# A change to a kernel

A Trainium2 kernel in raw Bass. Each change is traced through the code before it is run; then its result is given, and at the end why.

## The inputs

From the reference program:

~~~python
kernel_name = 'mk_adaln_attn_ffn_d1_seqx_r4_589c89'
~~~

The reference program's inputs, by name, type and shape:

~~~text
x: float32 [8, 512, 256]
fside_16xSxS_0: float32 [16, 512, 512]
cond_64: float32 [8, 64]
mask_BxS_bk0: bool [8, 512]
L0_cond_g_in: float32 [256]
L0_cond_null_attn_bias: float32 [16]
L0_cond_Wq: float32 [256, 1024]
L0_cond_Wkv: float32 [256, 128]
L0_cond_Wo: float32 [1024, 256]
L0_cond_g_out: float32 [256]
L0_attn_Wq: float32 [256, 256]
L0_attn_bq: float32 [256]
L0_attn_Wdown: float32 [256, 64]
L0_attn_bdown: float32 [64]
L0_attn_Wup: float32 [64, 512]
L0_attn_bup: float32 [512]
L0_attn_Wout: float32 [256, 256]
L0_attn_bout: float32 [256]
L0_cond2_wt: float32 [8, 256]
L0_cond2_wg: float32 [8, 64]
L0_cond2_w_gate: float32 [8, 256, 128]
L0_cond2_w_up: float32 [8, 256, 128]
L0_cond2_w_down: float32 [8, 128, 256]
L0_cond2_sw_gate: float32 [256, 256]
L0_cond2_sw_up: float32 [256, 256]
L0_cond2_sw_down: float32 [256, 256]
L0_ffn_in_proj_w: float32 [768, 256]
L0_ffn_in_proj_b: float32 [768]
L0_ffn_out_proj_w: float32 [256, 256]
L0_ffn_out_proj_b: float32 [256]
L0_ffn_ln1_g: float32 [256]
L0_ffn_ln1_b: float32 [256]
L0_ffn_ln2_g: float32 [256]
L0_ffn_ln2_b: float32 [256]
L0_ffn_w_group: float32 [256, 4]
L0_ffn_b_group: float32 [4]
L0_ffn_w_expert: float32 [4, 256, 2]
L0_ffn_b_expert: float32 [4, 2]
L0_ffn_w1: float32 [8, 256, 512]
L0_ffn_b1: float32 [8, 512]
L0_ffn_w2: float32 [8, 512, 256]
L0_ffn_b2: float32 [8, 256]
~~~

## The kernel

This version passes the check below. Parts that the changes do not touch are left out, as marked.

~~~python
from contextlib import ExitStack
import numpy as np
import concourse.bass as bass
from concourse import mybir
F32 = mybir.dt.float32
F32R = mybir.dt.float32r
I32 = mybir.dt.int32
U8 = mybir.dt.uint8
BF16 = mybir.dt.bfloat16
ALU = mybir.AluOpType
ACT = mybir.ActivationFunctionType
AX = mybir.AxisListType.X
P = 128
NB = 8
S = 512
NT = 4
D = 256
H = 16
DH = 64
NN = NB * NT
# ... lines 21 to 24 left out
LOTS = ([(0, t) for t in range(4)], [(1, t) for t in range(1, 4)] + [(3, 3)], [(2, 2), (2, 3)])
E8, M = 8, 128
NS_E = 2 * NN + E8
F = 512
# ... lines 29 to 41 left out
        self.idle, self.over, self.count, self.landed = {True: [], False: []}, set(), {}, []
# ... lines 43 to 50 left out
    def did(self, name, *key):
        step = 16 if name[:2] in ("d_", "i_") else 1
        if not self.real:
            if name not in self.sem:
                self.begin(name)
            i = self.sem[name][0]
            self.count[i] += step
            assert key not in self.value[name], (name, key)
            self.value[name][key] = self.count[i]
        return self.sem[name][1], step
# ... lines 61 to 70 left out
    def wait_ge(self, *conds):
        if not self.c.real:
            return
        want = {}
        flat = list(conds)
        while flat:
            x = flat.pop(0)
            if isinstance(x, list):
                flat = x + flat
            elif x is not None:
                i, sem = self.c.sem[x[0]]
                v = self.c.value[x[0]][x[1:]]
                if v > max(self.seen.get(i, 0), want.get(i, (0, 0))[0]):
                    want[i] = (v, sem)
        for i, (v, sem) in want.items():
            self.e.wait_ge(sem, v)
            self.seen[i] = v
class Cell:
    def __init__(self, ap, *over):
        self.ap, self.over = ap, list(over)
class Use:
    def __init__(self, i, cell):
        self.i, self.ap, self.room = i, cell.ap, cell.over
class Ring:
    def __init__(self, cells):
        self.cells = [c if isinstance(c, Cell) else Cell(c) for c in cells]
        self.n, self.taken = 0, {}
    def take(self, key, *over):
        if key not in self.taken:
            i = self.n % len(self.cells)
            self.n += 1
            self.taken[key] = Use(i, self.cells[i])
            self.cells[i].over = list(over)
        return self.taken[key]
    def of(self, key):
        return self.taken[key] if key in self.taken else Use(0, self.cells[0])
class Arena:
    def __init__(self, nc, start, end):
        self.nc, self.start, self.pos, self.end = nc, start, start, end
    def __call__(self, name, shape, dt=F32):
        size = int(np.prod(shape[1:])) * mybir.dt.size(dt)
        at = (self.pos + 31) // 32 * 32
        self.pos = at + size
        assert self.pos <= self.end, (name, self.pos, self.end)
        return self.nc.alloc_sbuf_tensor_at(name, list(shape), dt, offset=at)
# ... lines 116 to 118 left out
    def __call__(self, name, shape, dt=F32):
# ... lines 120 to 124 left out
def at(name, *key):
    return (name, *key)
def merge(*streams):
    done, out = [0] * len(streams), []
    total = max(n for _, n in streams)
    for k in range(1, total + 1):
        for i, (g, n) in enumerate(streams):
            while done[i] < n * k // total:
                done[i] += 1
                out += next(g, [])
    for g, _ in streams:
        for x in g:
            out += x
    return out
def weave(*streams):
# ... lines 140 to 148 left out
    rest = [x for g, _ in streams for part in g for x in part]
    if rest:
        yield rest
def cols(t):
    return t[tuple(slice(None) for _ in t.shape)]
# ... lines 154 to 168 left out
def head_steps(b):
# ... lines 170 to 183 left out
    def back(t):
# ... lines 185 to 187 left out
    for i in range(NT + 2):
        parts = []
# ... lines 190 to 196 left out
def order_one():
    out = [("ln_x", 0), ("norm_x", 0), ("fold_key",), ("turn_x", 0, 0), ("turn_x", 0, 1), ("keys", 0), ("vals", 0),
           ("fold_value",), ("queries", 0, 0)]
    half = H // 2
# ... lines 201 to 244 left out
    sb, top = Arena(nc, k.base, k.split), Arena(nc, k.split, k.hi)
# ... lines 246 to 257 left out
    k.bias = top("bias", [P, H, 1280])
# ... lines 259 to 294 left out
    k.ob.cells[0].over = [at("nvwo_mm", 0)]
    k.ob.cells[1].over = [at("d_zx", 0), at("d_ze", 0)]
# ... lines 297 to 300 left out
        cell.over = [at("wn1", 0), at("wn1", 1)]
    for step, *key in k.order1 + k.tail1:
        if step in ("hs", "hv"):
# ... lines 304 to 315 left out
    ins, did = k.ins, k.c.did
# ... lines 317 to 344 left out
    ins, did = k.ins, k.c.did
# ... lines 346 to 369 left out
def tensor_one(k, pe, w, order):
    did, ident = k.c.did, k.ident
# ... lines 372 to 429 left out
                          start=False, stop=True, tile_position=(DH * j, 0)).then_inc(*did("S", b, p, t, j))
# ... lines 431 to 524 left out
    did = k.c.did
# ... lines 526 to 575 left out
                dv.tensor_tensor_reduce(pb.ap[:, j, SEG[t]:SEG[t] + n], rS.of(("S", b, p, t, j)).ap[:, 0:n],
                                        k.bias[:, h, CAUSAL[t]:CAUSAL[t + 1]], -1.0, sn.ap[:, t, h:h + 1], ALU.add, ALU.min,
                                        ms.ap[:, 0, j, t:t + 1]).then_inc(*did("ttr", b, p, t, j))
# ... lines 579 to 587 left out
            dv.tensor_tensor(o.ap[:, :], rM.of(("values", b, p)).ap, r.ap[:, :], ALU.mult).then_inc(*did("oc", b, p))
# ... lines 589 to 616 left out
            dv.tensor_tensor(q.ap[:, :], rM.of(("q2", b, t)).ap[:, 0:D], k.bq[:, :], ALU.add).then_inc(*did("q2b", b, t))
        elif step in ("hs", "hv"):
# ... lines 619 to 651 left out
    did = k.c.did
# ... lines 653 to 692 left out
def scalar_one(k, ac, w, order):
    did = k.c.did
    rM, rS = k.rM, k.rS
    for step, *key in order:
# ... lines 697 to 701 left out
        elif step == "norm_x":
            b, n = key[0], k.lnx[0]
            w.wait_ge(at("lnx_nm", b))
            for t in range(NT):
                ac.activation(k.xin[:, t, :], k.xin[:, t, :], ACT.Identity, bias=k.nmr[:, t:t + 1],
                              scale=n["rs"][:, t:t + 1]).then_inc(*did("norm_x", b, t))
# ... lines 708 to 747 left out
        elif step == "turn_p":
# ... lines 749 to 751 left out
            kt, n = LOTS[lot][0][0], [4, 3, 2][lot] * P
# ... lines 753 to 787 left out
    did = k.c.did
# ... lines 789 to 810 left out
        elif step in ("hs", "hv"):
# ... lines 812 to 851 left out
def setup_two(k, nc, ins):
    sb, low = Arena(nc, k.split, k.hi), Arena(nc, k.base + 17 * 1024, k.split)
    k.tail = order_tail(k.tail1)
    k.order2 = order_two()
    k.yd = nc.dram_tensor("y_scratch", [NN, P, D], F32).ap()
# ... lines 857 to 860 left out
    k.before = sb("ew_before", [P, E8, E8])
# ... lines 862 to 883 left out
    k.kk = Ring([low(f"e_kk{i}", [P, 2, 2, M]) for i in range(3)])
# ... lines 885 to 887 left out
    k.bank = [Cell(k.ps[:, i, :]) for i in range(8)]
    k.rR, k.rL, k.rG = Ring(k.bank[0:1]), Ring(k.bank[2:3]), Ring([k.bank[1], k.bank[3]])
    k.rU, k.rD = Ring([k.bank[5], k.bank[6]]), Ring(k.bank[0:1])
# ... lines 891 to 898 stand in the diff
    k.mg1 = at_("mw_g1", [P, D])
    k.mb1 = at_("mw_b1", [P, D])
    k.mx = at_("m_x", [P, NT, D])
    k.end2 = at_.pos
def slot_tiles(sb, tag, n):
    ns = n + 7
    return dict(cum=[sb(f"{tag}_cum{i}", [P, n, E8]) for i in range(2)], more=sb(tag + "_more", [P, E8, n]),
                nt=sb(tag + "_nt", [P, E8]), first=sb(tag + "_first", [P, E8]), te=sb(tag + "_te", [P, ns]),
                pos=sb(tag + "_pos", [P, n]), tmp=sb(tag + "_tmp", [P, ns, E8]))
def pairs_of(j):
    return slice(2 * j * P, 2 * (j + 1) * P)
def sync_two(k, sp, w, order):
    did = k.c.did
    for step, *key in order:
        if step == "r_last":
            b = NB - 1
            w.wait_ge([at(f"d_x1_{t % 2}", b, t) for t in range(NT)])
            sp.dma_start(k.ex1[:, b * NT:NN, :], k.x1d[b * NT:NN].rearrange("t p d -> p t d")).then_inc(*did(f"d_ex1_{b}", 0))
        elif step == "shared":
            i = key[0]
            if i >= 3 and i % 2 == 1:
                b = (i - 3) // 2
                w.wait_ge(at("sh_y", b, 1))
                sp.dma_start(k.yd[b * NT:(b + 1) * NT].rearrange("t p d -> p t d"), cols(k.yb.of(b).ap)).then_inc(*did(f"d_yd{b % 2}", b))
        elif step == "expert":
            j = key[0]
            def fetch(n):
# ... lines 926 to 937 left out
def tensor_two(k, pe, w, order):
    did, ident = k.c.did, k.ident
# ... lines 940 to 1048 left out
def slots_rank(k, dv, w, tag, ring, n, thr, before):
    did, z = k.c.did, k.slots[tag]
    cum, more, nt, first = z["cum"], z["more"], z["nt"], z["first"]
# ... lines 1052 to 1077 left out
def slots_place(k, dv, w, tag, n, oh, posi, tei, iota):
    did, z, ns = k.c.did, k.slots[tag], n + 7
    exc, nt, first, te, pos, tmp = z["exc"], z["nt"], z["first"], z["te"], z["pos"], z["tmp"]
# ... lines 1081 to 1098 left out
def vector_two(k, dv, w, order):
    did = k.c.did
    for step, *key in order:
# ... lines 1102 to 1107 left out
        elif step in ("r_soft", "r_rank", "r_cnt", "r_oh"):
            route(k, dv, w, step, key[0])
        elif step == "gate":
# ... lines 1111 to 1113 left out
            col = lambda i: k.esm[:, i, n0:n1]
# ... lines 1115 to 1161 left out
def route(k, dv, w, step, g):
    did = k.c.did
    n0, n1 = g * GT, (g + 1) * GT
    lv, gv = k.lg[:, n0:n1, :], k.gt[:, n0:n1, :]
    col = lambda i: k.esm[:, i, n0:n1]
# ... lines 1167 to 1199 left out
def scalar_two(k, ac, w, order):
    did, ins = k.c.did, k.ins
    def load(name, i, dst, src):
        ac.dma_start(dst, src).then_inc(*did("d_" + name, i))
    for step, *key in order:
# ... lines 1205 to 1227 left out
        elif step == "r_turn":
            b = key[0]
            for c in range(2):
                w.wait_ge(at("e_tr", b, c))
                ac.activation(k.exT[:, b, c, :], k.rR.of(("turn", b, c)).ap, ACT.Copy).then_inc(*did("e_xT", b, c))
        elif step == "r_score":
# ... lines 1234 to 1236 left out
            ac.activation(l.ap[:, :], k.rR.of(("score", b)).ap[0:E8, :], ACT.Identity, bias=k.cs[:, b:b + 1], scale=0.5).then_inc(*did("e_lgT", b))
        elif step == "r_soft":
# ... lines 1239 to 1241 left out
            ac.activation(lv, lv, ACT.Exp).then_inc(*did("r_exp", g))
        elif step == "shared":
            i = key[0]
            if i < 2 * NB:
                l = k.lk.take(i, at("sh_ml", i))
                w.wait_ge(at("sh_mm", i), l.room)
                ac.activation(l.ap[:, 0, :], k.rG.of(("sh", i)).ap, ACT.Copy, scale=0.01).then_inc(*did("sh_lk", i))
            if i >= 3 and i % 2 == 1:
                b = (i - 3) // 2
                y = k.yb.take(b, at(f"d_yd{b % 2}", b))
                for v in range(2):
                    w.wait_ge(at("sh_d", b, v), y.room)
# ... lines 1254 to 1261 stand in the diff
            load("mw", 5, cols(k.mg1), row(ins["ln1_g"]))
            load("mw", 6, cols(k.mb1), row(ins["ln1_b"]))
            w.wait_ge(at("d_yd0", 0))
            load("m_x0", 0, cols(k.mx), k.yd[0:NT].rearrange("t p d -> p t d"))
        elif step == "expert":
            j = key[0]
            if j < NS_E // 2:
                t = k.esT.take(j, at("e_gu", j))
                w.wait_ge(at("e_sT_t", j), t.room)
                ac.activation(t.ap[:, :, :, :], k.rR.of(("e", j)).ap.rearrange("p (u c k) -> p u c k", u=2, c=2), ACT.Copy).then_inc(*did("e_sT", j))
            if 0 <= j - 1 < NS_E // 2:
# ... lines 1273 to 1276 left out
                ac.activation(q.ap[:, 0, :, :], m4[:, :, 0, :], ACT.Copy, scale=0.01).then_inc(*did("e_lk", n))
            if 0 <= j - 2 < NS_E // 2:
# ... lines 1279 to 1281 left out
                ac.activation(a.ap[:, :, :], k.rU.of(("e", n)).ap[:, 0:2 * P].rearrange("p (u k) -> p u k", u=2), ACT.Copy).then_inc(*did("e_aS", n))
def gpsimd_two(k, po, w, order):
    for step, *key in order:
        if step == "scatter":
            w.wait_ge(at("e_posi", 0), at("d_ze", 0))
            for n in range(NN):
# ... lines 1288 to 1449 stand in the diff
        if step == "p_turn":
            b, c = key
            m = k.qM.take(("turn", b, c), at("m_yT", b, c))
            w.wait_ge(at("m_ga", b, NT - 1, 1), m.room)
            for t in range(NT):
# ... lines 1455 to 1502 stand in the diff
            i.then_inc(*did("m_AV", b, g, kt))
        elif step == "m_back":
            b, g = key
            m = k.qM.take(("back", b, g), at("m_on", b, g))
            w.wait_ge(at("m_of", b, g), m.room)
            for t in range(NT):
                i = pe.transpose(m.ap[:, t * P:(t + 1) * P], k.of[:, t * P:(t + 1) * P], ident[:, :])
            i.then_inc(*did("m_ofT", b, g))
# ... lines 1511 to 1524 left out
def vector_three(k, dv, w, order):
    did = k.c.did
# ... lines 1527 to 1540 stand in the diff
                y = k.myg.of((b, t, u))
                w.wait_ge(at(f"i_mg{y.i}", b, t, u))
                w.wait_ge(at("m_ga", b, t, 0) if u else at("d_mx", b) if b else at("d_m_x0", 0))
                n = u * NN + b * NT + t
                dv.scalar_tensor_tensor(k.mx[:, t, :], y.ap[:, :], k.egate[:, n:n + 1], k.mx[:, t, :], ALU.mult, ALU.add).then_inc(*did("m_ga", b, t, u))
        elif step == "p_v":
            b, u = key
            m, v = k.qM.of(("v", b, u)), k.va.take(b, at("m_AV", b, 3, NT - 1))
            w.wait_ge(at("m_v", b, u), v.room)
            for i in range(2):
# ... lines 1551 to 1576 stand in the diff
            ot = k.ots.take(b, at("m_oTt", b, NT - 1))
            w.wait_ge(at("m_ofT", b, g))
# ... lines 1579 to 1582 left out
            dv.tensor_tensor(ot.ap[:, :, 4 * g:4 * g + 4, :], m4[:, :, :, 0:16],
                             k.rc[:, :, :].unsqueeze(3).broadcast_to([P, NT, G4, 16]), ALU.mult).then_inc(*did("m_on", b, g))
        elif step == "f_out":
            b, t = key
            z, n = k.zb.of((b, t)), k.lnm[0]
            w.wait_ge(at("m_wo", b, t), at("m_zb", b, t))
            dv.tensor_tensor(z.ap[:, :], k.qM.of(("fo", b, t)).ap[:, 0:D], z.ap[:, :], ALU.add).then_inc(*did("m_zs", b, t))
            w.wait_ge(at("m_zs", b, t))
# ... lines 1591 to 1623 stand in the diff
            w.wait_ge(at("m_oTt", b, t), q.room)
# ... lines 1625 to 1647 stand in the diff
            for u in range(2):
                y = k.myg.take((b, t, u), at("m_ga", b, t, u))
# ... lines 1650 to 1672 stand in the diff
            po.tensor_tensor(z.ap[:, :], z.ap[:, :], k.mb1[:, :], ALU.add).then_inc(*did("m_lb", b, t))
def order_four():
    out = [("h_load",)]
    for g in range(NB // GB):
# ... lines 1677 to 1695 left out
    sb = Spaces(*k.spare)
# ... lines 1697 to 1729 left out
def sync_four(k, sp, w, order):
    did = k.c.did
    for step, *key in order:
        if step == "h_load":
# ... lines 1734 to 1740 stand in the diff
        elif step == "h_expert":
            j = key[0]
            def fetch(n):
                x = k.hxs.of(n)
                w.wait_ge(at("i_hsc", NN - 1), x.room)
                sp.dma_start(x.ap[:, :], k.xsd[n * P:(n + 1) * P, :]).then_inc(*did(f"d_hxs{n % 4}", n))
# ... lines 1747 to 1751 left out
            if 0 <= j - 3 < NS_H:
                n = j - 3
                w.wait_ge(at("h_yb", n))
                sp.dma_start(k.ysd[n * P:(n + 1) * P, :], k.hys.of(n).ap[:, :]).then_inc(*did(f"d_hys{n % 3}", n))
        elif step == "h_norm":
            b = key[0]
            w.wait_ge(at("h_res", b, NT - 1))
            sp.dma_start(k.out[b].rearrange("(t p) d -> p t d", p=P), k.hxr[:, b * NT:(b + 1) * NT, :]).then_inc(*did("d_out", b))
    w.wait_ge(at("d_out", NB - 1))
def tensor_four(k, pe, w, order):
    did, ident = k.c.did, k.ident
# ... lines 1763 to 1833 left out
    did = k.c.did
# ... lines 1835 to 1880 left out
def gating(k, dv, w, g):
    did = k.c.did
    G, X, n = 4, 2, GT
    n0, n1 = g * GT, (g + 1) * GT
    l, s_, wv = k.hlg[:, n0:n1, :], k.hsm[:, :, n0:n1, :], k.cw[:, n0:n1, :]
    gl, xl = l[:, :, 0:4], l[:, :, 4:12].rearrange("p t (g x) -> p t g x", g=G)
    col = lambda i: s_[:, i, :, 0]
# ... lines 1888 to 1891 left out
    dv.tensor_copy(l, k.hT4.of(("back", g)).ap[:, 0:GT * 12].rearrange("p (t e) -> p t e", t=GT)).then_inc(*did("h_lgc", g))
# ... lines 1893 to 1933 left out
def scalar_four(k, ac, w, order):
    did, ins = k.c.did, k.ins
    def load(name, i, dst, src):
        ac.dma_start(dst, src).then_inc(*did("d_" + name, i))
# ... lines 1938 to 1985 left out
    did = k.c.did
# ... lines 1987 to 2003 left out
class Kernel:
    def __init__(self, nc, ctx, ins, out):
        self.nc, self.ins, self.out = nc, ins, out
        self.c = Counts(nc, ctx)
        self.fence = ctx.enter_context(nc.semaphore("fence"))
        self.ps = ctx.enter_context(nc.psum_tensor("ps", [P, 8, 512], F32))
        self.x1d = nc.dram_tensor("x1_scratch", [NN, P, D], F32).ap()
        self.x2d = nc.dram_tensor("x2_scratch", [NN, P, D], F32).ap()
        self.xsd = nc.dram_tensor("xs_scratch", [(NN + 7) * P, D], F32).ap()
        self.xed = nc.dram_tensor("xe_scratch", [(2 * NN + 8) * P, D], F32).ap()
        self.lo, self.hi = nc.sbuf_base, nc.sbuf_usable_end
        sb = Arena(nc, self.lo, self.hi)
        self.ident = sb("ident", [P, P])
# ... lines 2017 to 2019 left out
        self.base = sb.pos
# ... lines 2021 to 2108 left out
        for part in range(PARTS):
# ... lines 2110 to 2130 left out
def constants():
    before = np.tril(np.ones((8, 8), np.float32), -1)
    wide = lambda v: np.ascontiguousarray(np.broadcast_to(v.astype(np.float32), (P, v.size)))
    return {
        "c_upper": np.triu(np.ones((P, P), np.float32), 1),
        "c_thr": wide(np.arange(2 * NB * NT) * P),
        "c_iota": wide(np.arange(80)),
# ... lines 2138 to 2146 stand in the diff
        "null_bias": a["L0_cond_null_attn_bias"], "cond_wq": a["L0_cond_Wq"], "cond_wkv": a["L0_cond_Wkv"],
        "cond_wo": a["L0_cond_Wo"],
        "attn_wq": a["L0_attn_Wq"], "attn_bq": a["L0_attn_bq"], "attn_wdown": a["L0_attn_Wdown"],
        "attn_bdown": a["L0_attn_bdown"], "attn_wup": a["L0_attn_Wup"], "attn_bup": a["L0_attn_bup"],
        "attn_wout": a["L0_attn_Wout"], "attn_bout": a["L0_attn_bout"],
        "condT": np.ascontiguousarray(a["cond_64"].T),
# ... lines 2153 to 2160 stand in the diff
        "w_expert": a["L0_ffn_w_expert"], "b_expert": a["L0_ffn_b_expert"].reshape(8),
        "w1": a["L0_ffn_w1"], "b1": a["L0_ffn_b1"], "w2": a["L0_ffn_w2"], "b2": a["L0_ffn_b2"],
    }
    t.update(constants())
# ... lines 2165 to 2170 left out
    ins = {k: nc.dram_tensor("in_" + k, v.shape, mybir.dt.from_np(v.dtype), kind="ExternalInput").ap()
           for k, v in arrays.items()}
# ... lines 2173 to 2176 left out
~~~

## The check

Each version is built for the chip and then run in the instruction-level simulator with its race detector on. The run must end, and the outputs must be finite and agree with the reference within bounds. A version can fail by a data race, a semaphore race, a deadlock, NaN or inf, wrong values, a read of memory that it has not written, or a refusal by the build. The simulator fills memory that was never written with NaN and refuses most reads of bytes that still belong to an earlier tile.

## Change 1, to the kernel above

~~~diff
--- before.py
+++ after.py
@@ -891,8 +891,9 @@
     k.lgT = Ring([sb(f"e_lgT{i}", [E8, S]) for i in range(2)])
     k.cs = sb("e_cs", [E8, NB])
     at_ = Arena(nc, k.base, k.base + 17 * 1024)
-    k.mwi = at_("mw_wi", [P, 2, 3 * D])
-    k.mbic = at_("mw_bic", [P, 6])
+    k.mwqk = at_("mw_wqk", [P, 2, NT * P])
+    k.mwv = at_("mw_wv", [P, 2, D])
+    k.mbqk = at_("mw_bqk", [P, NT + 2])
     k.mbv = at_("mw_bv", [P, D])
     k.mwo = at_("mw_wo", [P, 2, D])
     k.mbo = at_("mw_bo", [P, D])
@@ -1254,8 +1255,9 @@
                     ac.activation(y.ap[:, 2 * v:2 * v + 2, :], k.rD.of(("sh", b, v)).ap.rearrange("p (t d) -> p t d", t=2),
                                   ACT.Copy).then_inc(*did("sh_y", b, v))
         elif step == "mha_load":
-            load("mw", 0, cols(k.mwi), ins["wi"].rearrange("(c p) n -> p c n", p=P))
-            load("mw", 1, cols(k.mbic), ins["bic"])
+            load("mw", 0, cols(k.mwqk), ins["wi_qk"].rearrange("(c p) n -> p c n", p=P))
+            load("mw", 7, cols(k.mwv), ins["wi_v"].rearrange("(c p) n -> p c n", p=P))
+            load("mw", 1, cols(k.mbqk), ins["bi_qk"])
             load("mw", 2, cols(k.mbv), row(ins["bi"][2 * D:3 * D]))
             load("mw", 3, cols(k.mwo), ins["wo2"].rearrange("(c p) n -> p c n", p=P))
             load("mw", 4, cols(k.mbo), row(ins["bo2"]))
@@ -1288,162 +1290,113 @@
                 for u in range(2):
                     po.indirect_dma_start(k.xed, bass.IndirectOffsetOnAxis(ap=k.epos[:, u * NN + n:u * NN + n + 1], axis=0),
                                           k.ex1[:, n, :], None).then_inc(*k.c.did("i_sc", n, u))
-G4, KS, KM = 4, 128, 96
-def project_steps(b):
-    yield [("p_x", b)]
-    yield [("p_gather", b, 0), ("p_gather", b, 1)]
-    yield [("p_blend", b, 0), ("p_gather", b, 2)]
-    yield [("p_blend", b, 1), ("p_gather", b, 3)]
-    yield [("p_blend", b, 2)]
-    yield [("p_blend", b, 3), ("p_keep", b)]
-    yield []
-    for c in range(2):
-        yield [("p_turn", b, c)]
-    yield [("p_qk", b, 0, 0)]
-    yield [("p_qk", b, 0, 1)]
-    yield [("p_store", b, 0), ("p_qk", b, 1, 0)]
-    yield [("p_qk", b, 1, 1)]
-    yield [("p_store", b, 1), ("p_v", b, 0)]
-    yield [("p_v", b, 1)]
-def maxima_steps(b):
-    for h in range(H):
+G4 = 4
+SLOTS = 8 * G4
+def fetch_steps(b):
+    return {4: [("p_x", b)], 6: [("p_gather", b, 0)], 8: [("p_gather", b, 1)], 11: [("p_blend", b, 0)],
+            12: [("p_gather", b, 2)], 14: [("p_blend", b, 1)], 15: [("p_gather", b, 3)], 18: [("p_blend", b, 2)],
+            22: [("p_blend", b, 3)], 23: [("p_keep", b)]}
+TURN, QK, VAL, FT, FO = (0, 1), (4, 6, 8, 12), (14, 16), (13, 15, 21, 23), (20, 22, 28, 30)
+def period(b):
+    out = [[] for _ in range(SLOTS)]
+    more = {}
+    if b + 2 < NB:
+        more.update({TURN[c]: [("p_turn", b + 2, c)] for c in range(2)})
+        more.update({QK[g]: [("p_qk", b + 2, g)] for g in range(G4)})
+        more.update({VAL[u]: [("p_v", b + 2, u)] for u in range(2)})
+    if 1 <= b <= NB:
+        more.update({FT[t]: [("f_turn", b - 1, t)] for t in range(NT)})
+        more.update({FO[t]: [("f_out", b - 1, t)] for t in range(NT)})
         for t in range(NT):
-            neg = [("m_neg", b, h // 4 - 1)] if h % 4 == 0 and h and t == 3 else []
-            yield neg + [("m_max", b, h, t)]
-    yield [("m_neg", b, 3)]
-def attend_steps(b):
-    for g in range(4):
-        for kt in range(NT + 1):
-            back = [("m_back", b, g - 1)] if kt == 1 and g else []
-            if kt < NT:
-                for j in range(4):
-                    yield back + [("m_st", b, g, kt, j)]
-                    back = []
-            if kt:
-                yield [("m_av", b, g, kt - 1)]
-        yield [("m_of", b, g)] + ([("m_load", b + 2, g - 1)] if b + 2 < NB and g else [])
-    yield [("m_back", b, 3)]
-def finish_steps(b):
-    for t in range(NT + 1):
-        if t < NT:
-            yield [("f_turn", b, t)]
-        if t:
-            yield [("f_out", b, t - 1)]
-def grouped_steps():
-    for _ in range(4):
-        yield []
-    for x in range(E8):
-        yield [("g_w1", x)]
-        yield [("g_w2", x)]
-    yield [("g_b1",)]
+            more.setdefault(FO[t] + 1, []).append(("f_norm", b - 1, t))
+    fetch = fetch_steps(b + 3) if b + 3 < NB else {}
+    for s in range(SLOTS):
+        g, t, half = s // 8, s % 8 // 2, s % 2
+        if 0 <= b < NB:
+            out[s].append(("m_st", b, g, t, 1 - half))
+        if b + 1 < NB:
+            out[s].append(("m_max", b + 1, g, t, half))
+        n = 32 * b + s
+        v = n - 3
+        if v >= 0 and v % 2 == 0 and v // 32 < NB:
+            out[s].append(("m_av", v // 32, v % 32 // 8, v % 8 // 2))
+            if v % 8 == 6:
+                out[s].append(("m_of", v // 32, v % 32 // 8))
+        if s % 8 == 3 and 0 <= n - 11 < 32 * NB:
+            out[s].append(("m_back", (n - 11) // 32, (n - 11) % 32 // 8))
+        if s % 8 == 2 and 0 <= n + 24 < 32 * NB:
+            out[s].append(("m_neg", (n + 24) // 32, (n + 24) % 32 // 8))
+        out[s] += fetch.get(s, []) + more.get(s, [])
+    if b == NB - 1:
+        load = [x for e in range(E8) for x in (("g_w1", e), ("g_w2", e))] + [("g_b1",)]
+        for i, x in enumerate(load):
+            out[i + 4].append(x)
+    return [x for part in out for x in part]
 def order_three():
-    out = [("m_init",)] + [x for part in project_steps(0) for x in part] + [("m_load", 0, g) for g in range(4)]
-    out += merge((maxima_steps(0), 65), (project_steps(1), 15)) + [("m_load", 1, g) for g in range(4)]
-    for b in range(NB):
-        streams = [(attend_steps(b), 86)]
-        if b + 1 < NB:
-            streams.append((maxima_steps(b + 1), 65))
-        if b >= 1:
-            streams.append((finish_steps(b - 1), 8))
-        if b + 2 < NB:
-            streams.append((project_steps(b + 2), 34))
-        if b == NB - 1:
-            streams.append((grouped_steps(), 21))
-        out += merge(*streams)
-        if b + 2 < NB:
-            out.append(("m_load", b + 2, 3))
-    return out + [x for part in finish_steps(NB - 1) for x in part]
+    first = lambda b: [x for part in fetch_steps(b).values() for x in part]
+    out = [("m_init",)] + first(0) + [("p_turn", 0, 0), ("p_turn", 0, 1)]
+    out += [("p_qk", 0, g) for g in range(G4)] + [("p_v", 0, 0), ("p_v", 0, 1)] + first(1)
+    for b in range(-1, NB + 1):
+        out += period(b)
+    return out
 def setup_three(k, nc, ins):
     sb = Arena(nc, k.end2, k.hi)
     k.order3 = order_three()
-    k.scr = nc.dram_tensor("qk_scratch", [2, 4, D, S], F32).ap()
-    k.mbq = sb("m_bq", [P, 2])
-    at_x = (sb.pos + 31) // 32 * 32
+    k.w1, k.w2 = sb("hw_w1", [P, E8, 2 * F]), sb("hw_w2", [P, E8, 4 * D])
+    k.b1 = sb("hw_b1", [P, E8 * F])
+    rest = (sb.pos + 31) // 32 * 32
+    k.mbq = sb("m_bq", [P, G4])
     k.yT = sb("m_yT", [P, 2, S])
     k.myg = Ring([sb(f"m_yg{i}", [P, D]) for i in range(4)])
-    k.full = sb("m_full", [P, S])
-    parts = [sb(f"m_part{i}", [P, 2, S], F32R) for i in range(2)]
-    k.part = Ring(parts)
-    k.part.cells[0].over = [at(f"d_kone{i}", 3) for i in range(8)]
-    k.mone = parts[0][0:2, 0, :]
-    end_x = at_q = (sb.pos + 31) // 32 * 32
-    k.qst = [sb(f"m_qs{i}", [KS, G4, S], F32R) for i in range(8)]
-    at_k = (sb.pos + 31) // 32 * 32
-    k.kst = [sb(f"m_ks{i}", [KS, G4, S], F32R) for i in range(8)]
+    k.q2 = Ring([sb(f"m_q{i}", [P, S]) for i in range(12)])
+    k.k2 = Ring([sb(f"m_k{i}", [P, S]) for i in range(12)])
+    for i in range(12):
+        k.k2.cells[i].over = [at("m_k0", i)]
     k.va = Ring([sb(f"m_va{i}", [P, NT, H, 32]) for i in range(3)])
     for i in range(3):
         k.va.cells[i].over = [at("m_va1", i)]
-    k.mmx = Ring([sb(f"m_mx{i}", [P, NT, H]) for i in range(2)])
-    k.mhl = sb("m_mhl", [4, 2, S], F32R)
+    k.mmx = Ring([sb(f"m_mx{i}", [P, NT, P]) for i in range(3)])
+    for i in range(3):
+        k.mmx.cells[i].over = [at("m_mx0", i)]
     k.pt = Ring([sb(f"m_pt{i}", [P, G4, S]) for i in range(2)])
     k.of = sb("m_of", [P, S])
     k.rc = sb("m_rc", [P, NT, G4])
     k.ots = Ring([sb(f"m_ot{i}", [P, NT, H, 16]) for i in range(2)])
     k.moT = Ring([sb(f"m_oT{i}", [P, 2, P]) for i in range(2)])
-    k.zb = Ring([sb(f"m_z{i}", [P, D]) for i in range(2)])
+    k.zb = Ring([sb(f"m_z{i}", [P, D]) for i in range(4)])
     k.lnm = ln_tiles(sb, "m_ln", 1)
-    k.qM, k.qS = Ring([k.ps[:, i, :] for i in (0, 6)]), Ring([k.ps[:, i, :] for i in (1, 2, 3)])
-    k.qE, k.qO = Ring([k.ps[:, i, :] for i in (4, 5)]), Ring([k.ps[:, 7, :]])
-    half = 4 * G4 * S * 4
-    a1, a2, a3 = Arena(nc, at_q, at_q + half), Arena(nc, at_k, at_k + half), Arena(nc, at_x, end_x)
-    k.w1, k.w2 = a1("hw_w1", [P, E8, 2 * F]), a2("hw_w2", [P, E8, 4 * D])
-    k.b1 = a3("hw_b1", [P, E8 * F])
-    k.spare = [Arena(nc, at_q + half, at_q + 2 * half), Arena(nc, a3.pos, end_x), Arena(nc, k.base, at_x),
-               Arena(nc, at_k + half, at_k + 2 * half), Arena(nc, at_k + 2 * half, k.hi)]
-def stack(b, g):
-    return b % 2 * 4 + g
+    k.qM, k.qS = Ring([k.ps[:, 6, :]]), Ring([k.ps[:, 0:2, :], k.ps[:, 2:4, :]])
+    k.qE, k.qO = Ring([k.ps[:, 4:6, :]]), Ring([k.ps[:, 7, :]])
+    k.spare = [Arena(nc, rest, k.hi), Arena(nc, k.base, k.end2)]
+def band(ap, j):
+    return ap[32 * j:32 * j + 32]
 def sync_three(k, sp, w, order):
     did = k.c.did
     for step, *key in order:
-        if step == "m_init":
-            w.wait_ge(at("m_one", 1), [at("m_z0", i) for i in range(8)])
-            for i in range(8):
-                for j in range(G4):
-                    sp.dma_start(k.kst[i][KM:KM + 2, j, :].bitcast(F32), k.mone.bitcast(F32)).then_inc(*did(f"d_kone{i}", j))
-        elif step == "p_x":
+        if step == "p_x":
             b = key[0]
             if b:
                 w.wait_ge(at("m_tr", b - 1, 1), at("d_myd", b - 1), at(f"d_yd{b % 2}", b))
                 sp.dma_start(cols(k.mx), k.yd[b * NT:(b + 1) * NT].rearrange("t p d -> p t d")).then_inc(*did("d_mx", b))
+        elif step == "p_qk":
+            b, g = key
+            q, u = k.q2.of((b, g)), k.k2.take((b, g), at("m_ST", b, g, NT - 1, 1), at("m_ST", b, g, NT - 1, 0))
+            w.wait_ge(at("m_qkc", b, g), u.room)
+            for j in range(4):
+                sp.dma_start(u.ap[32 * j:32 * j + 16, :], q.ap[32 * j + 16:32 * j + 32, :]).then_inc(*did(f"d_k{u.i}", b, g, j))
         elif step == "p_keep":
             b = key[0]
             w.wait_ge(at("m_ga", b, NT - 1, 1))
             sp.dma_start(k.yd[b * NT:(b + 1) * NT].rearrange("t p d -> p t d"), cols(k.mx)).then_inc(*did("d_myd", b))
-        elif step == "p_store":
-            b, x = key
-            for i in range(2):
-                u = k.part.of((b, x, i))
-                w.wait_ge(at("m_lo" if i else "m_hi", b, x, 1))
-                if i == 0:
-                    w.wait_ge(at("m_lo", b, x, 1))
-                if b >= 2:
-                    w.wait_ge([at(f"d_st{stack(b, g)}", b - 2, g, 7) for g in range(4)])
-                sp.dma_start(k.scr[b % 2, 2 * x + i].rearrange("(c p) t -> p c t", p=P), u.ap[:, :, :].bitcast(F32)).then_inc(*did(f"d_sc{2 * x + i}", b))
-        elif step == "m_load":
-            b, g = key
-            i, n = stack(b, g), 0
-            w.wait_ge([at(f"d_sc{x}", b) for x in range(4)])
-            w.wait_ge(at("m_ST", b - 2, g, NT - 1, 3) if b >= 2 else at(f"d_kone{i}", 3))
-            for bufs, order_ in ((k.qst, (0, 0, 1, 1)), (k.kst, (2, 3, 2, 3))):
-                for s_, p_ in enumerate(order_):
-                    sp.dma_start(bufs[i][16 * s_:16 * s_ + 16, :, :].bitcast(F32),
-                                 k.scr[b % 2, p_, 64 * g:64 * g + 64].rearrange("(h d) t -> d h t", d=16)).then_inc(*did(f"d_st{i}", b, g, n))
-                    n += 1
-        elif step == "m_neg":
-            b, g = key
-            i = stack(b, g)
-            w.wait_ge(at("m_nlo", b, g), at("m_z1", i), at("m_S", b, 4 * g + 3, NT - 1))
-            for u in range(2):
-                sp.dma_start(k.qst[i][KM + u:KM + u + 1, :, :].bitcast(F32), k.mhl[:, u, :].bitcast(F32)).then_inc(*did(f"d_mr{i}", b, g, u))
         elif step == "f_turn":
             b, t = key
             z = k.zb.of((b, t))
             w.wait_ge(z.room, at("d_myd", b))
-            sp.dma_start(z.ap[:, :], k.yd[b * NT + t]).then_inc(*did(f"d_mz{t % 2}", b, t))
-        elif step == "f_out":
+            sp.dma_start(z.ap[:, :], k.yd[b * NT + t]).then_inc(*did(f"d_mz{t}", b, t))
+        elif step == "f_norm":
             b, t = key
             w.wait_ge(at("m_lb", b, t))
-            sp.dma_start(k.x2d[b * NT + t], k.zb.of((b, t)).ap[:, :]).then_inc(*did(f"d_x2_{t % 2}", b, t))
+            sp.dma_start(k.x2d[b * NT + t], k.zb.of((b, t)).ap[:, :]).then_inc(*did(f"d_x2_{t}", b, t))
 def tensor_three(k, pe, w, order):
     did, ident = k.c.did, k.ident
     for step, *key in order:
@@ -1455,48 +1408,54 @@
                 i = pe.transpose(m.ap[:, t * P:(t + 1) * P], k.mx[:, t, c * P:(c + 1) * P], ident[:, :])
             i.then_inc(*did("m_tr", b, c))
         elif step == "p_qk":
-            b, x, c = key
-            m = k.qM.take(("qk", b, x, c), at("m_full", b, x, c))
+            b, g = key
+            m = k.qM.take(("qk", b, g), at("m_qkc", b, g))
             w.wait_ge(at("m_yT", b, 1), at("d_mw", 6), m.room)
-            for j in range(2):
-                i = pe.matmul(m.ap, k.mwi[:, j, x * D + c * P:x * D + (c + 1) * P], k.yT[:, j, :], start=(j == 0), stop=(j == 1))
-            i.then_inc(*did("m_qk", b, x, c))
+            for c in range(2):
+                i = pe.matmul(m.ap, k.mwqk[:, c, g * P:(g + 1) * P], k.yT[:, c, :], start=(c == 0), stop=(c == 1))
+            i.then_inc(*did("m_qk", b, g))
         elif step == "p_v":
             b, u = key
             m = k.qM.take(("v", b, u), at("m_vc", b, u))
             w.wait_ge(at("m_yT", b, 1), m.room)
             for i in range(2):
-                for j in range(2):
+                for c in range(2):
                     t = 2 * u + i
-                    x = pe.matmul(m.ap[:, i * D:(i + 1) * D], k.yT[:, j, t * P:(t + 1) * P], k.mwi[:, j, 2 * D:3 * D],
-                                  start=(j == 0), stop=(j == 1))
+                    x = pe.matmul(m.ap[:, i * D:(i + 1) * D], k.yT[:, c, t * P:(t + 1) * P], k.mwv[:, c, :],
+                                  start=(c == 0), stop=(c == 1))
             x.then_inc(*did("m_v", b, u))
         elif step == "m_max":
-            b, h, t = key
-            i = stack(b, h // 4)
-            m = k.qS.take((b, h, t), at("m_max", b, h, t))
-            w.wait_ge(at(f"d_st{i}", b, h // 4, 7), at("m_z0", i), at("m_z1", i), m.room)
-            pe.matmul(m.ap, k.qst[i][0:KM, h % 4, t * P:(t + 1) * P], k.kst[i][0:KM, h % 4, :], start=True, stop=True).then_inc(*did("m_S", b, h, t))
+            b, g, t, half = key
+            m, q, kk = k.qS.take((b, g, t, half), at("m_max", b, g, t, half)), k.q2.of((b, g)), k.k2.of((b, g))
+            w.wait_ge(at("m_qkc", b, g), at(f"d_k{kk.i}", b, g, 3), m.room)
+            for i in range(2):
+                j = 2 * half + i
+                x = pe.matmul(m.ap[:, i, :], band(q.ap, j)[:, t * P:(t + 1) * P], band(kk.ap, j), start=True, stop=True,
+                              tile_position=(32 * j, 0))
+            x.then_inc(*did("m_S", b, g, t, half))
         elif step == "m_neg":
             b, g = key
-            m, x = k.qM.take(("neg", b, g), at("m_nlo", b, g)), k.mmx.of(b)
-            w.wait_ge(at("m_max", b, 4 * g + 3, NT - 1), m.room)
+            m, x = k.qM.take(("neg", b, g), at("m_less", b, g)), k.mmx.of((b, g))
+            w.wait_ge(at("m_max", b, g, NT - 1, 1), m.room)
             for t in range(NT):
-                i = pe.transpose(m.ap[0:G4, t * P:(t + 1) * P], x.ap[:, t, G4 * g:G4 * g + G4], ident[:, :])
+                i = pe.transpose(m.ap[:, t * P:(t + 1) * P], x.ap[:, t, :], ident[:, :])
             i.then_inc(*did("m_mT", b, g))
         elif step == "m_st":
-            b, g, kt, j = key
-            i = stack(b, g)
-            m = k.qE.take((b, g, kt, j), at("m_exp", b, g, kt, j))
-            w.wait_ge(at(f"d_st{i}", b, g, 7), at(f"d_mr{i}", b, g, 1), m.room)
-            pe.matmul(m.ap, k.kst[i][:, j, kt * P:(kt + 1) * P], k.qst[i][:, j, :], start=True, stop=True).then_inc(*did("m_ST", b, g, kt, j))
+            b, g, kt, half = key
+            m, q, kk = k.qE.take((b, g, kt, half), at("m_exp", b, g, kt, half)), k.q2.of((b, g)), k.k2.of((b, g))
+            w.wait_ge(at("m_less", b, g), m.room)
+            for i in range(2):
+                j = 2 * half + i
+                x = pe.matmul(m.ap[:, i, :], band(kk.ap, j)[:, kt * P:(kt + 1) * P], band(q.ap, j), start=True, stop=True,
+                              tile_position=(32 * j, 0))
+            x.then_inc(*did("m_ST", b, g, kt, half))
         elif step == "m_av":
             b, g, kt = key
             v, p = k.va.of(b), k.pt.of((b, g, kt))
             if kt == 0:
                 k.qO.take((b, g), at("m_of", b, g))
             m = k.qO.of((b, g))
-            w.wait_ge(at("m_exp", b, g, kt, 3), at("m_vc", b, 1), m.room if kt == 0 else None)
+            w.wait_ge([at("m_exp", b, g, kt, j) for j in range(2)], at("m_vc", b, 1), m.room if kt == 0 else None)
             for j in range(4):
                 i = pe.matmul(m.ap[32 * j:32 * j + 32, :], v.ap[:, kt, 4 * g + j, :], p.ap[:, j, :],
                               start=(kt == 0), stop=(kt == NT - 1), tile_position=(0, 32 * j))
@@ -1527,14 +1486,10 @@
     for step, *key in order:
         if step == "m_init":
             w.wait_ge(at("d_mw", 6))
-            dv.tensor_scalar(k.mbq[:, :], k.mbic[:, 0:2], 0.25, None, ALU.mult).then_inc(*did("m_bq", 0))
-            dv.memset(k.mone.bitcast(F32), 1.0).then_inc(*did("m_one", 0))
-            w.wait_ge(at("m_one", 0))
-            dv.tensor_copy(k.mone, k.mone.bitcast(F32)).then_inc(*did("m_one", 1))
-            for i in range(8):
-                dv.memset(k.qst[i][64:KS, :, :].bitcast(F32), 0.0).then_inc(*did("m_z1", i))
+            dv.tensor_scalar(k.mbq[:, :], k.mbqk[:, 0:G4], k.mbqk[:, G4:G4 + 1], None, ALU.mult).then_inc(*did("m_bq", 0))
             for i in range(3):
                 dv.memset(k.va.cells[i].ap[:, :, :, :], 1.0).then_inc(*did("m_va1", i))
+                dv.memset(k.mmx.cells[i].ap[:, :, :], 0.0).then_inc(*did("m_mx0", i))
         elif step == "p_blend":
             b, t = key
             for u in range(2):
@@ -1551,26 +1506,16 @@
                 x = dv.tensor_tensor(v.ap[:, 2 * u + i, :, 0:16], heads(m.ap[:, i * D:(i + 1) * D]), heads(k.mbv[:, :]), ALU.add)
             x.then_inc(*did("m_vc", b, u))
         elif step == "m_max":
-            b, h, t = key
-            x = k.mmx.take(b, at("m_mT", b, 3))
-            w.wait_ge(at("m_S", b, h, t), x.room)
-            dv.tensor_reduce(x.ap[:, t, h:h + 1], k.qS.of((b, h, t)).ap, AX, ALU.max).then_inc(*did("m_max", b, h, t))
+            b, g, t, half = key
+            x = k.mmx.take((b, g), at("m_mT", b, g))
+            w.wait_ge(at("m_S", b, g, t, half), x.room)
+            dv.tensor_reduce(x.ap[:, t, 64 * half:64 * half + 64].rearrange("p (i r) -> p i r", i=2)[:, :, 16],
+                             k.qS.of((b, g, t, half)).ap, AX, ALU.max).then_inc(*did("m_max", b, g, t, half))
         elif step == "m_neg":
             b, g = key
-            m = k.qM.of(("neg", b, g)).ap[0:G4, :]
+            q = k.q2.of((b, g)).ap
             w.wait_ge(at("m_mT", b, g))
-            if (b, g) != (0, 0):
-                b0, g0 = (b, g - 1) if g else (b - 1, 3)
-                w.wait_ge(at(f"d_mr{stack(b0, g0)}", b0, g0, 1))
-            dv.tensor_scalar(k.mhl[:, 0, :], m, -1.0, None, ALU.mult).then_inc(*did("m_nhi", b, g))
-            w.wait_ge(at("m_nhi", b, g))
-            dv.scalar_tensor_tensor(k.mhl[:, 1, :], m, -1.0, k.mhl[:, 0, :].bitcast(F32), ALU.mult, ALU.subtract).then_inc(*did("m_nlo", b, g))
-        elif step == "m_of":
-            b, g = key
-            w.wait_ge(at("m_AV", b, g, NT - 1))
-            if (b, g) != (0, 0):
-                w.wait_ge(at("m_ofT", *((b, g - 1) if g else (b - 1, 3))))
-            dv.tensor_copy(k.of[:, :], k.qO.of((b, g)).ap).then_inc(*did("m_of", b, g))
+            dv.tensor_tensor(q[:, :], q[:, :], k.qM.of(("neg", b, g)).ap, ALU.subtract).then_inc(*did("m_less", b, g))
         elif step == "m_back":
             b, g = key
             m4 = k.qM.of(("back", b, g)).ap.rearrange("p (t h d) -> p t h d", t=NT, h=G4)
@@ -1591,33 +1536,41 @@
             if (b, t) != (0, 0):
                 w.wait_ge(at("m_xn", *((b, t - 1) if t else (b - 1, NT - 1))))
             ln_stats(k, dv, w, "lnm", key, n, [z.ap[:, :]])
+        elif step == "f_norm":
+            b, t = key
+            z, n = k.zb.of((b, t)), k.lnm[0]
             w.wait_ge(at("lnm_rs", b, t))
             dv.tensor_scalar(z.ap[:, :], z.ap[:, :], n["mv"][:, 0, 0:1], n["rs"][:, 0:1], ALU.subtract, ALU.mult).then_inc(*did("m_xn", b, t))
 def scalar_three(k, ac, w, order):
     did, ins = k.c.did, k.ins
     for step, *key in order:
-        if step == "p_turn":
+        if step == "m_init":
+            w.wait_ge(at("d_mw", 6))
+            for i in range(12):
+                ac.activation(k.k2.cells[i].ap[:, :], k.mbqk[:, G4 + 1:G4 + 2].broadcast_to([P, S]), ACT.Copy).then_inc(*did("m_k0", i))
+        elif step == "p_turn":
             b, c = key
             w.wait_ge(at("m_tr", b, c))
             if b:
                 w.wait_ge(at("m_v", b - 1, 1))
             ac.activation(k.yT[:, c, :], k.qM.of(("turn", b, c)).ap, ACT.Copy).then_inc(*did("m_yT", b, c))
         elif step == "p_qk":
-            b, x, c = key
-            m = k.qM.of(("qk", b, x, c)).ap
-            w.wait_ge(at("m_qk", b, x, c), at("m_bq", 0))
-            if (b, x, c) != (0, 0, 0):
-                w.wait_ge(at("m_lo", *((b, x, 0) if c else (b, 0, 1) if x else (b - 1, 1, 1))))
-            if x == 0:
-                i = ac.activation(k.full[:, :], m, ACT.Identity, bias=k.mbq[:, c:c + 1], scale=0.25)
-            else:
-                i = ac.activation(k.full[:, :], m, ACT.Identity, bias=k.mbic[:, 2 + c:3 + c])
-            i.then_inc(*did("m_full", b, x, c))
+            b, g = key
+            u = k.q2.take((b, g), at("m_ST", b, g, NT - 1, 1), at("m_ST", b, g, NT - 1, 0))
+            w.wait_ge(at("m_qk", b, g), at("m_bq", 0), u.room)
+            ac.activation(u.ap[:, :], k.qM.of(("qk", b, g)).ap, ACT.Identity, bias=k.mbq[:, g:g + 1],
+                          scale=k.mbqk[:, G4:G4 + 1]).then_inc(*did("m_qkc", b, g))
+        elif step == "m_of":
+            b, g = key
+            w.wait_ge(at("m_AV", b, g, NT - 1))
+            if (b, g) != (0, 0):
+                w.wait_ge(at("m_ofT", *((b, g - 1) if g else (b - 1, 3))))
+            ac.activation(k.of[:, :], k.qO.of((b, g)).ap, ACT.Copy).then_inc(*did("m_of", b, g))
         elif step == "m_st":
-            b, g, kt, j = key
+            b, g, kt, half = key
             p = k.pt.take((b, g, kt), at("m_AV", b, g, kt))
-            w.wait_ge(at("m_ST", b, g, kt, j), p.room)
-            ac.activation(p.ap[:, j, :], k.qE.of((b, g, kt, j)).ap, ACT.Exp).then_inc(*did("m_exp", b, g, kt, j))
+            w.wait_ge(at("m_ST", b, g, kt, half), p.room)
+            ac.activation(p.ap[:, 2 * half:2 * half + 2, :], k.qE.of((b, g, kt, half)).ap, ACT.Exp).then_inc(*did("m_exp", b, g, kt, half))
         elif step == "f_turn":
             b, t = key
             q = k.moT.take((b, t), at("m_wo", b, t))
@@ -1625,23 +1578,16 @@
             ac.activation(q.ap[:, :, :], k.qM.of(("fT", b, t)).ap[:, 0:D].rearrange("p (c k) -> p c k", c=2), ACT.Copy).then_inc(*did("m_oT", b, t))
         elif step == "g_w1":
             x = key[0]
-            w.wait_ge([at("m_ST", NB - 2, g, NT - 1, 3) for g in range(4)])
             ac.dma_start(k.w1[:, x, :].rearrange("p (c f) -> p c f", c=2), ins["w1"][x].rearrange("(c p) f -> p c f", p=P)).then_inc(*did("d_hw", x, 0))
         elif step == "g_w2":
             x = key[0]
             ac.dma_start(k.w2[:, x, :].rearrange("p (c d) -> p c d", c=4), ins["w2"][x].rearrange("(c p) d -> p c d", p=P)).then_inc(*did("d_hw", x, 1))
         elif step == "g_b1":
-            b = NB - 1
-            w.wait_ge(at("m_tr", b, 1), at("d_myd", b), at("m_v", b, 1), at("m_lo", b, 1, 1), at("m_ga", b, NT - 1, 1),
-                      [at(f"d_sc{x}", b) for x in range(4)])
             ac.dma_start(k.b1[:, :], row(ins["b1"].rearrange("x f -> (x f)"))).then_inc(*did("d_hw", E8, 0))
 def gpsimd_three(k, po, w, order):
     did = k.c.did
     for step, *key in order:
-        if step == "m_init":
-            for i in range(8):
-                po.memset(k.kst[i][64:KS, :, :].bitcast(F32), 0.0).then_inc(*did("m_z0", i))
-        elif step == "p_gather":
+        if step == "p_gather":
             b, t = key
             if (b, t) == (0, 0):
                 w.wait_ge([at(f"d_eys{n % 3}", n) for n in range(NS_E // 2 - 3, NS_E // 2)])
@@ -1650,23 +1596,19 @@
                 n = u * NN + b * NT + t
                 w.wait_ge(y.room)
                 po.indirect_dma_start(y.ap[:, :], None, k.yed, bass.IndirectOffsetOnAxis(ap=k.epos[:, n:n + 1], axis=0)).then_inc(*did(f"i_mg{y.i}", b, t, u))
-        elif step == "p_qk":
-            b, x, c = key
-            hi, lo = k.part.take((b, x, 0), at(f"d_sc{2 * x}", b)), k.part.take((b, x, 1), at(f"d_sc{2 * x + 1}", b))
-            w.wait_ge(at("m_full", b, x, c), hi.room)
-            po.tensor_scalar(hi.ap[:, c, :], k.full[:, :], 1.0, 1.0, ALU.mult, ALU.mult).then_inc(*did("m_hi", b, x, c))
-            w.wait_ge(at("m_hi", b, x, c), lo.room)
-            po.tensor_tensor(lo.ap[:, c, :], k.full[:, :], hi.ap[:, c, :].bitcast(F32), ALU.subtract).then_inc(*did("m_lo", b, x, c))
         elif step == "f_turn":
             b, t = key
-            z = k.zb.take((b, t), at(f"d_x2_{t % 2}", b, t))
-            w.wait_ge(at(f"d_mz{t % 2}", b, t))
+            z = k.zb.take((b, t), at(f"d_x2_{t}", b, t))
+            w.wait_ge(at(f"d_mz{t}", b, t))
             po.tensor_tensor(z.ap[:, :], z.ap[:, :], k.mbo[:, :], ALU.add).then_inc(*did("m_zb", b, t))
         elif step == "f_out":
             b, t = key
             z, n = k.zb.of((b, t)), k.lnm[0]
             w.wait_ge(at("lnm_ve", b, t))
             po.tensor_tensor(n["rs"][:, 0:1], n["ve"][:, 0:1], k.mhalf[:, 0:1], ALU.pow).then_inc(*did("lnm_rs", b, t))
+        elif step == "f_norm":
+            b, t = key
+            z = k.zb.of((b, t))
             w.wait_ge(at("m_xn", b, t))
             po.tensor_tensor(z.ap[:, :], z.ap[:, :], k.mg1[:, :], ALU.mult).then_inc(*did("m_lg", b, t))
             w.wait_ge(at("m_lg", b, t))
@@ -1734,7 +1676,7 @@
             for src, dst, name in ((k.x2d, k.x2, "hx2"), (k.x1d, k.hxr, "hxr")):
                 for b in range(NB):
                     if name == "hx2":
-                        w.wait_ge([at(f"d_x2_{t % 2}", b, t) for t in range(NT)])
+                        w.wait_ge([at(f"d_x2_{t}", b, t) for t in range(NT)])
                     else:
                         w.wait_ge([at(f"d_hx2{i}", 0) for i in range(NB)])
                     sp.dma_start(dst[:, b * NT:(b + 1) * NT, :], src[b * NT:(b + 1) * NT].rearrange("t p d -> p t d")).then_inc(*did(f"d_{name}{b}", 0))
@@ -2138,9 +2080,15 @@
         "c_ident": np.eye(P, dtype=np.float32),
         "c_before": np.ascontiguousarray(np.broadcast_to(before, (P, 8, 8))),
     }
+def side_by_side(q, key):
+    both = np.stack([v.reshape(*v.shape[:-1], H, 16) for v in (q, key)], -2)
+    return np.ascontiguousarray(both.reshape(*q.shape[:-1], 2 * D))
 def layout(inputs):
     a = {k: np.ascontiguousarray(v) for k, v in inputs.items()}
     col = lambda v, n: np.ascontiguousarray(v.reshape(n, P).T)
+    wi, bi = a["L0_ffn_in_proj_w"], a["L0_ffn_in_proj_b"]
+    place = np.arange(P) % 32
+    rows = np.stack([np.where(place < 16, 0.25, 1.0), place == 16], 1).astype(np.float32)
     t = {
         "x": a["x"], "fside": a["fside_16xSxS_0"], "cond": a["cond_64"], "mask": a["mask_BxS_bk0"].view(np.int32),
         "g_in": col(a["L0_cond_g_in"], 2), "g_out": col(a["L0_cond_g_out"], 2),
@@ -2153,8 +2101,8 @@
         "moe_wt": np.ascontiguousarray(a["L0_cond2_wt"].T), "moe_wg": np.ascontiguousarray(a["L0_cond2_wg"].T),
         "moe_gate": a["L0_cond2_w_gate"], "moe_up": a["L0_cond2_w_up"], "moe_down": a["L0_cond2_w_down"],
         "sh_gate": a["L0_cond2_sw_gate"], "sh_up": a["L0_cond2_sw_up"], "sh_down": a["L0_cond2_sw_down"],
-        "wi": np.ascontiguousarray(a["L0_ffn_in_proj_w"].T), "bi": a["L0_ffn_in_proj_b"],
-        "bic": col(a["L0_ffn_in_proj_b"], 6),
+        "wi_qk": side_by_side(wi[0:D].T, wi[D:2 * D].T), "wi_v": np.ascontiguousarray(wi[2 * D:3 * D].T), "bi": bi,
+        "bi_qk": np.ascontiguousarray(np.concatenate([side_by_side(bi[0:D], bi[D:2 * D]).reshape(NT, P).T, rows], 1)),
         "wo2": np.ascontiguousarray(a["L0_ffn_out_proj_w"].T), "bo2": a["L0_ffn_out_proj_b"],
         "ln1_g": a["L0_ffn_ln1_g"], "ln1_b": a["L0_ffn_ln1_b"], "ln2_g": a["L0_ffn_ln2_g"], "ln2_b": a["L0_ffn_ln2_b"],
         "w_group": a["L0_ffn_w_group"], "b_group": a["L0_ffn_b_group"],
~~~

### Trace

1. The diff, in order.
 - Weights: `mwi`/`mbic` become `mwqk`, `mwv`, `mbqk` [P, 6]. `mha_load` gains key 7 on `d_mw`.
 - Schedule: the merged streams become `period(b)`, 32 slots each. `f_norm` is split from `f_out`.
 - `setup_three`: the 8+8 stacked F32R tiles become `q2`, `k2` (12 each, F32), and `mmx` becomes three [P, NT, P] tiles. `zb` goes to 4. PSUM is `qS` banks 0-1 and 2-3, `qE` 4-5, `qM` 6, `qO` 7. `w1`, `w2`, `b1` get their own space.
 - Sync: DRAM scratch and `d_kone/d_sc/d_st/d_mr` go. `d_k{i}`, `d_mz{t}`, `d_x2_{t}` come.
 - Tensor, vector, scalar, gpsimd: row-tiled scores, `m_less` in place on `q2`, `m_of` moved to the scalar engine, `m_k0` fill.
 - `h_load` waits on `d_x2_{t}`; the host layout changes.

2. Host layout. `side_by_side` makes (…,16,2,16) and flattens to 512 columns, so group g holds four heads of 32 rows: 16 query, 16 key. `bi_qk` is 4 columns plus `rows`, making 6, which matches `NT + 2`. Column 4 is 0.25 on query rows and 1 on key rows; column 5 is 1 on row 16 of each band. `mbq` is bias times column 4, and the activation scales by column 4. This gives 0.25(q+b) and k+b.

3. Does row 16 corrupt the scores? `k2` is first filled with column 5: row 16 is one, rows 17-31 zero. The DMA then fills rows 0-15 with keys from `q.ap[32*j+16:32*j+32]`. In `m_max` the 32-row contraction gives q·k plus key0 of the query, so the maximum carries that key0. `mmx` has the maximum at column 32j+16 and zeros elsewhere by memset; its transpose lies on row 32j+16. `m_less` leaves row 16 as key0 − (max + key0) = −max, and other rows unchanged. `m_st` then gives q·k − max. The arithmetic is right, and every byte read is written.

4. Operand shapes. Half 0 writes columns 0-63 viewed as [2, 32], element 16, hence 16 and 48; half 1 gives 80 and 112. The reduce takes [P, 2, 512] to [P, 2]. `m_less` has one PSUM input, which the Trainium skill's PSUM page permits (at most one). Each matmul fills exactly one 2 KiB bank: `m.ap[:, i, :]`.

5. Can two row tiles meet in one bank? The Trainium skill's PSUM page says different row tiles may not access one bank at once. Within a step i=0 and i=1 go to different banks. `qE` is reused by the other half only after `m.room`, the previous `m_exp`, which waits `m_ST`. `qS` reuse waits `m_max`. It closes.

6. Space. Weights: 4096+2048+32+1024+2048+1024+1024+1024+4096 = 16416, as before, under 17408. Phase three, new: 81920 (w1, w2, b1) + 32 + 4096 + 4096 + 24576 + 24576 + 24576 + 6144 + 16384 + 2048 + 64 + 8192 + 2048 + 4096 = 202848 plus `lnm`. Old: 18464 + 131072 + 24576 + 512 + 4096 + 16384 + 2048 + 64 + 8192 + 2048 + 2048 = 209504 plus `lnm`. The new one is smaller. Spare total is the same, hi − base − 81920, in two pieces instead of five. The phase-four sizes are left out.

7. `d_mw`: issue order is 0, 7, 1, 2, 3, 4, 5, 6, so key 6 has the full 128 and every wait names it.

8. Schedule by hand. With k the group number and n = 32b + s: maxima at 8(k−4) to 8(k−4)+7, `m_neg` at 8(k−3)+2, `m_st` from 8k, `m_av` of kt at 8k+2kt+3, `m_of` at 8k+9, `m_back` at 8k+11. First: k=0 has maxima at −32..−25, `m_neg` at −22, `m_st` at 0. Last: k=31 has maxima at 216..223, `m_neg` 226, `m_st` 248, `m_of` 257, `m_back` 259, inside period 8. Each wait points backwards in the list every engine walks.

9. Could a single `qM` lock up? Each take waits for the previous consumer, which is in the same step. Consumer waits: `m_qkc` on `m_ST` of three batches earlier; `m_vc` on `m_AV(b-1,3,3)` at slot 1 against slot 14; `m_oT` on `m_wo` two earlier (t=2 at slot 21, `f_out` 0 at 20); `m_on` on `m_oTt(b-2)`, slot 23 of an earlier period. All earlier. Dictionary collisions in `more`: TURN 0,1; QK 4,6,8,12; VAL 14,16; FT 13,15,21,23; FO 20,22,28,30 are disjoint, and the `f_norm` entries append.

10. Fetch stream. Period b fetches b+3. `p_x` at slot 4 follows `p_turn(b+2)` at 0 and 1 and waits `m_tr`, `d_myd`. Gather 2 at slot 12 needs blend 0 at 11; gather 3 at 15 needs blend 1 at 14. It closes.

11. `q2` races. The DMA reads key rows; `m_S` waits `d_k…, 3`, the full count of four transfers; `m_less` follows `m_mT`, which follows all `m_max`. The scalar overwrite waits both halves of `m_ST`. `k2` reuse has the same room, and its first use waits `m_k0`.

12. Is `pt` safe? `m_av` waits both `m_exp` halves; `pt` of kt+2 waits `m_AV` of kt, at 8k+3 before 8k+4. `m_of` on the scalar engine waits `m_AV` and the previous `m_ofT`, and the next `qO` take waits `m_of`.

13. LayerNorm split. `f_out(t)` on vector waits `m_xn(t-1)`, issued in `f_norm` at FO+1: 21 before 22, 29 before 30; 23 before 28. `rs` is rewritten only after `lnm_ve` of the next tile, hence after `m_xn`. `zb` with 4 cells pairs with `d_mz{t}`, `d_x2_{t}`; sync waits `z.room`, so each semaphore has one store in flight.

14. Removed waits of `g_w1` and `g_b1`: they protected shared space, now dedicated. By period 7 the scalar engine is ordered after phase two's `d_eys` through gather, blend and turn. Early writes: `k2` at offset 114720, `va` 139296, `mmx` up to 170016, inside 18464..174112, which the old `m_init` memsets wrote equally early. The fence itself is left out, as is phase four's use of the old `zb` address.

15. Weighing. No printed line leaves a read unwritten, a wait forward or a bank shared. The riskiest new access is the in-place `m_less` over `q2`, closed by `m_mT` after `m_max(…, NT-1, 1)` and `m_S` after `d_k`. Residual risk lies in left-out phase-four placement. The forecast is a pass.

Verdict before the run: it passes the check (chance of passing: 80 in 100).

### Result

The version passed the check. It also gave the right result on a Trainium2 chip.

## Why change 1 passed

A near version deadlocked:

~~~text
DeadlockException: Deadlock detected!
simulate(): machine quiescent with 59 timeline(s) still parked — deadlock:
  core 0 I-18199: parked on SemWait { wait: SyncWait { sync_type: semaphore, id: 174, ant_name: Some("s73"), wait_mode: sem_ge_imm, wait_value: Some(34), wait_reg: None }, receive_overhead_ns: 7 }
  core 0 I-24668: parked on SemWait { wait: SyncWait { sync_type: semaphore, id: 147, ant_name: Some("s46"), wait_mode: sem_ge_imm, wait_value: Some(92), wait_reg: None }, receive_overhead_ns: 8 }
[cut]
~~~

From that version to this one:

~~~diff
--- before.py
+++ after.py
@@ -1364,5 +1364,5 @@
     k.ots = Ring([sb(f"m_ot{i}", [P, NT, H, 16]) for i in range(2)])
     k.moT = Ring([sb(f"m_oT{i}", [P, 2, P]) for i in range(2)])
-    k.zb = Ring([sb(f"m_z{i}", [P, D]) for i in range(2)])
+    k.zb = Ring([sb(f"m_z{i}", [P, D]) for i in range(4)])
     k.lnm = ln_tiles(sb, "m_ln", 1)
     k.qM, k.qS = Ring([k.ps[:, 6, :]]), Ring([k.ps[:, 0:2, :], k.ps[:, 2:4, :]])
@@ -1393,9 +1393,9 @@
             z = k.zb.of((b, t))
             w.wait_ge(z.room, at("d_myd", b))
-            sp.dma_start(z.ap[:, :], k.yd[b * NT + t]).then_inc(*did(f"d_mz{t % 2}", b, t))
+            sp.dma_start(z.ap[:, :], k.yd[b * NT + t]).then_inc(*did(f"d_mz{t}", b, t))
         elif step == "f_norm":
             b, t = key
             w.wait_ge(at("m_lb", b, t))
-            sp.dma_start(k.x2d[b * NT + t], k.zb.of((b, t)).ap[:, :]).then_inc(*did(f"d_x2_{t % 2}", b, t))
+            sp.dma_start(k.x2d[b * NT + t], k.zb.of((b, t)).ap[:, :]).then_inc(*did(f"d_x2_{t}", b, t))
 def tensor_three(k, pe, w, order):
     did, ident = k.c.did, k.ident
@@ -1599,6 +1599,6 @@
         elif step == "f_turn":
             b, t = key
-            z = k.zb.take((b, t), at(f"d_x2_{t % 2}", b, t))
-            w.wait_ge(at(f"d_mz{t % 2}", b, t))
+            z = k.zb.take((b, t), at(f"d_x2_{t}", b, t))
+            w.wait_ge(at(f"d_mz{t}", b, t))
             po.tensor_tensor(z.ap[:, :], z.ap[:, :], k.mbo[:, :], ALU.add).then_inc(*did("m_zb", b, t))
         elif step == "f_out":
@@ -1677,5 +1677,5 @@
                 for b in range(NB):
                     if name == "hx2":
-                        w.wait_ge([at(f"d_x2_{t % 2}", b, t) for t in range(NT)])
+                        w.wait_ge([at(f"d_x2_{t}", b, t) for t in range(NT)])
                     else:
                         w.wait_ge([at(f"d_hx2{i}", 0) for i in range(NB)])
~~~

The place most easily broken is the reuse of `zb`. In `period`, slot 21 first receives `f_turn` for t=2 (`FT` is 13, 15, 21, 23), and then `f_norm` for t=0 is appended, since `FO[0] + 1` is 21. The sync queue therefore issues the t=2 load first, behind `w.wait_ge(z.room, at("d_myd", b))`.

With two cells, t=2 takes t=0's cell, so `z.room` is the store of t=0. That store is issued by the same queue, later in slot 21, under `f_norm`. Sync waits on its own later instruction, already at b=0. Pool stops too: its `f_turn` waits for the load, ahead of the `f_norm` work that the store needs.

With `for i in range(4)`, cell t is freed by the previous batch's `d_x2_{t}`, issued one period earlier. Four cells, not the renamed semaphores, break the cycle.

The message reports 59 parked timelines. The two printed waits, on s73 for 34 and s46 for 92, are likely compute waits downstream; the sync wait is not among the printed lines. The rule is from the code: an in-order queue must not wait for what it issues later.

The trace in hindsight. The forecast was right. Steps 9 and 13 came nearest: step 9 saw that "the f_norm entries append", and step 13 paired four `zb` cells with their semaphores. Neither tested the order inside slot 21, where `f_turn` t=2 precedes `f_norm` t=0, so the real risk closed only in part. Step 8's order was checked for attention steps alone.

Step 14 is false in "inside 18464..174112, which the old m_init memsets wrote equally early": those memsets covered only partitions 64 to 127 of the stacks at 18464..149536; only `va`, 149536..174112, was filled on all partitions. The new fills cover all 128 partitions.

Recounted and right: 202848, 209504, 16416 and the slots of step 8. The fence and phase-four placement rested on left-out lines; the pass settles them for this run.

To carry over. When a schedule splits a step and reuses a small ring, list each queue's order inside a slot and check that a wait for a cell's release comes after that release is issued on the same queue.
